# A change to a kernel

A Trainium2 kernel in Tile for eight cores. Each change is traced through the code before it is run; then its result is given, and at the end why.

## The inputs

From the reference program:

~~~python
kernel_name = 'mk_adj_ffn_d1_adj_r2_a4f6fe'
~~~

The reference program's inputs, by name, type and shape, before any split over the cores:

~~~text
x: bfloat16 [32, 256, 128]
adj: bfloat16 [256, 256]
L0_gnn_W1: bfloat16 [256, 128]
L0_gnn_b1: bfloat16 [256]
L0_gnn_g1: bfloat16 [256]
L0_gnn_be1: bfloat16 [256]
L0_gnn_W2: bfloat16 [128, 256]
L0_gnn_b2: bfloat16 [128]
L0_gnn_g2: bfloat16 [128]
L0_gnn_be2: bfloat16 [128]
L0_ffn_Wg: bfloat16 [128, 8]
L0_ffn_bg: bfloat16 [8]
L0_ffn_W1: bfloat16 [8, 128, 256]
L0_ffn_b1: bfloat16 [8, 256]
L0_ffn_W2: bfloat16 [8, 256, 128]
L0_ffn_b2: bfloat16 [8, 128]
~~~

## The kernel

This version passes the check below. Lines that stand in the diff are not repeated here, as marked.

~~~python
import concourse.bass as bass
import concourse.tile as tile
from concourse import mybir
from concourse.replica_groups import (
    PhysicalAddress,
    logical_to_physical_core_id,
    get_dma_mask_from_physical,
)
ACT = mybir.ActivationFunctionType
ALU = mybir.AluOpType
AX = mybir.AxisListType
F32 = mybir.dt.float32
BF16 = mybir.dt.bfloat16
PE = mybir.EngineType.PE
ACTE = mybir.EngineType.Activation
DVE = mybir.EngineType.DVE
POOL = mybir.EngineType.Pool
SP = mybir.EngineType.SP
EPS = 1e-5
E, D, H, P = 8, 128, 256, 128
def input_shard_spec():
    return {"x": (("core_a", "core_b", "hbm"), None, None)}
def kernel(tc: tile.TileContext, ins: dict, outs: list) -> None:
    nc = tc.nc
    out = outs[0]
    x = ins["x"]
    groups = [list(range(8))]
    GT = ((0, 1), (2, 3, 4, 5), (6, 7))
    with (
        tc.sbuf_pool(name="const", bufs=1) as cp,
        tc.sbuf_pool(name="work", bufs=1) as wp,
        tc.sbuf_pool(name="hbuf", bufs=5) as hp,
        tc.psum_pool(name="pacc", bufs=1) as pa,
    ):
        a_sb = cp.tile([P, 2, 256], BF16, name="a_sb")
        nc.scalar.dma_start(out=a_sb[:], in_=ins["adj"].rearrange("(p c) m -> p c m", c=2))
        x_sb = cp.tile([P, 8, D], BF16, name="x_sb")
        xh = [x_sb[:, 4 * h:4 * h + 4] for h in range(2)]
        for hf in range(2):
            nc.sync.dma_start(
                out=xh[hf].rearrange("p (b c) d -> p b c d", c=2),
# ... lines 42 to 63 stand in the diff
        nc.sync.dma_start(out=fb2[:], in_=ins["L0_ffn_b2"][:, :])
# ... lines 65 to 71 stand in the diff
                rank = arm.logical % 8
                if rank == 0:
                    cc.wait_entry_barrier(synchronizes=[g[:] for g in gout])
                    for g in range(3):
                        bs = sorted({t // 2 for t in GT[g]})
                        for j, b in enumerate(bs):
                            nc.sync.dma_start(out=ov[:, 0, b], in_=o_sb[g][:, j * 256:(j + 1) * 256])
                        cc.wait_inc(cc.sems[g], 7 * 8, acquire=[gout[g][:, 1:]])
                        for j, b in enumerate(bs):
                            nc.sync.dma_start(out=ov[:, 1:, b], in_=gout[g][:, 1:, j * 256:(j + 1) * 256])
                else:
                    tgt = logical_to_physical_core_id(arm.logical - rank, arm.node_id_4)
                    pa0 = PhysicalAddress.from_phys(tgt, node_id=arm.node_id_4)
                    mask = get_dma_mask_from_physical(arm.pa.phys, tgt)
                    if bin(mask).count("1") == 16:
                        mask = mask & (0xFF00 if rank % 2 else 0x00FF)
                    assert bin(mask).count("1") == 8
                    for g in range(3):
                        cc.remote_dma(
# ... lines 91 to 98 stand in the diff
    nc.vector.memset(ones_bf[:], 1.0)
    eps_t = cp.tile([P, 1], F32, name="eps_t")
    nc.vector.memset(eps_t[:], EPS)
    junk1 = cp.tile([P, 1], F32, name="junk1")
    nc.scalar.activation(junk1[:], eps_t[:], ACT.Abs_reciprocal_sqrt)
    ident_f = cp.tile([P, P], F32, name="ident_f")
    nc.gpsimd.affine_select(out=ident_f[:], in_=ones[:], pattern=[[-1, P]], compare_op=ALU.is_equal, fill=0.0, base=0, channel_multiplier=1)
    ident = cp.tile([P, P], BF16, name="ident")
# ... lines 107 to 114 stand in the diff
        nc.vector.memset(z[:], 0.0)
    def rowsel(K, name):
# ... lines 117 to 149 stand in the diff
        o = GT[g].index(t)
        nc.tensor.matmul(x1p[g][:, o:o + n], lhsT=ident[:], rhs=src, start=True, stop=False, skip_group_check=True)
    with tc.psum_pool(name="p1", bufs=1) as pp:
        def sm(shape, dt, name):
            return pp.tile(shape, dt, name=name, tag="s", bufs=1)
        def hb(shape, dt, name):
# ... lines 156 to 162 stand in the diff
        def bns(h, i):
            nc.vector.bn_stats(out=lns[h][:, i], in_=xh[h][:, i])
# ... lines 165 to 171 stand in the diff
        ajunk = wp.tile([P, 512], BF16, name="ajunk")
        for c in range(2):
            nc.scalar.activation(ajunk[:, 256 * c:256 * c + 256], a_sb[:, c], ACT.Identity, accum_out=rs[:, c:c + 1])
# ... lines 175 to 199 stand in the diff
        for c in range(2):
            for c2 in range(2):
# ... lines 202 to 271 stand in the diff
                nc.vector.tensor_scalar(out=v[:, k:k + 1], in0=ps[:, k:k + 1], scalar1=ps[:, k:k + 1], scalar2=ps[:, n + k:n + k + 1], op0=ALU.mult, op1=ALU.subtract)
            r = wp.tile([P, n], F32, name=name + "r")
            nc.scalar.activation(r[:], v[:], ACT.Abs_reciprocal_sqrt, bias=eps_t[:, 0:1], scale=-1.0)
            gm = wp.tile([P, n], F32, name=name + "g")
            nc.vector.tensor_tensor(out=gm[:], in0=ps[:, 0:n], in1=gam, op=ALU.mult)
            return r, gm
        ps_g1 = sm([P, 4], F32, "ps_g1")
        nc.tensor.matmul(ps_g1[:], lhsT=gat1[:], rhs=sel1[:], start=True, stop=True)
        r1, gm1 = bn_head(ps_g1, 2, gb[:, 0:2], "b1")
        sc1 = wp.tile([P, 2], F32, name="sc1")
        t0 = wp.tile([P, 1], F32, name="t0")
        nt1 = wp.tile([P, 1], F32, name="nt1")
        nc.vector.scalar_tensor_tensor(out=t0[:], in0=r1[:, 0:1], scalar=gm1[:, 0:1], in1=gb[:, 2:3], op0=ALU.mult, op1=ALU.subtract, reverse1=True)
        nc.vector.tensor_mul(sc1[:], r1[:], gb[:, 0:2])
        nc.vector.scalar_tensor_tensor(out=nt1[:], in0=r1[:, 1:2], scalar=gm1[:, 1:2], in1=gb[:, 3:4], op0=ALU.mult, op1=ALU.subtract)
        rl = [[wp.tile([P, 512], BF16, name=f"rl{k}{q}") for q in range(2)] for k in range(2)]
        nc.scalar.activation(rl[0][0][:], ps_h[0][0][:], ACT.Relu, bias=t0[:], scale=sc1[:, 0:1])
# ... lines 289 to 295 stand in the diff
                nc.tensor.matmul(ps_o[q][:], lhsT=gwt[:, 2 + k], rhs=rl[k][q][:], start=(k == 0), stop=(k == 1))
        so = wp.tile([P, 6], F32, name="so")
        nc.vector.bn_stats(out=so[:], in_=ps_o[0][:])
        nc.scalar.activation(ajunk[:], ps_o[1][:], ACT.Square, accum_out=u_c[:, 3:4])
        nc.vector.bn_aggr(out=u_c[:, 0:2], in_=so[:])
        nc.vector.scalar_tensor_tensor(out=u_c[:, 1:2], in0=u_c[:, 0:1], scalar=u_c[:, 0:1], in1=u_c[:, 1:2], op0=ALU.mult, op1=ALU.add)
# ... lines 302 to 319 stand in the diff
        nc.vector.scalar_tensor_tensor(out=t2[:], in0=r2[:], scalar=gm2[:], in1=gb[:, 5:6], op0=ALU.mult, op1=ALU.subtract, reverse1=True)
        nc.vector.tensor_mul(sc2[:], r2[:], gb[:, 4:5])
        yT = [wp.tile([P, 256], BF16, name=f"yT{i}") for i in range(4)]
        def ymake(i):
            src = ps_o[i // 2][:, (i % 2) * 256:(i % 2) * 256 + 256]
            if i < 2:
                nc.scalar.activation(yT[i][:], src, ACT.Identity, bias=t2[:], scale=sc2[:])
            else:
                nc.vector.tensor_scalar(out=yT[i][:], in0=src, scalar1=sc2[:], scalar2=t2[:], op0=ALU.mult, op1=ALU.add)
# ... lines 329 to 334 stand in the diff
        def st_bn(g, lo, hi):
            for i in range(lo, hi):
                nc.vector.bn_stats(out=ln2[g][:, i], in_=x1p[g][:, i])
        def st_ag(g):
            for i in range(len(GT[g])):
                nc.vector.bn_aggr(out=mv2[g][:, i], in_=ln2[g][:, i])
        ymake(0)
        ymake(2)
        yadd(0)
        ymake(1)
        st_bn(0, 0, 2)
        st_ag(0)
        yadd(2)
        yadd(1)
        nc.scalar.activation(rs2[0][:], mv2[0][:, :, 1], ACT.Abs_reciprocal_sqrt, bias=eps_t[:, 0:1])
        ymake(3)
        yadd(3)
    with tc.psum_pool(name="p2", bufs=1, reuse_waits="tile") as pp:
        def sm(shape, dt, name):
            return pp.tile(shape, dt, name=name, tag="t", bufs=1)
        xT = [wp.tile([P, len(g) * P], BF16, name=f"xT{i}") for i, g in enumerate(GT)]
        maskT = [wp.tile([E, len(g) * P], BF16, name=f"maskT{i}") for i, g in enumerate(GT)]
        mbc = [wp.tile([P, E, len(g) * P], BF16, name=f"mbc{i}") for i, g in enumerate(GT)]
        def rs_pool(g):
# ... lines 359 to 384 stand in the diff
            for i in range(n):
                nc.tensor.transpose(ps_m[:, i], msk[g][:, i], ident[:])
            nc.vector.tensor_copy(maskT[g][:].rearrange("p (i f) -> p i f", i=n), ps_m[:])
        def mask_dma(g, es):
# ... lines 389 to 399 stand in the diff
        steps = []
# ... lines 401 to 407 stand in the diff
            n = 512 // len(es)
            pv = ps1[:].rearrange("p a f -> p (a f)").rearrange("p (j k n) -> p j k n", k=2, n=n)
# ... lines 410 to 422 stand in the diff
                in1=m.unsqueeze(2).to_broadcast([P, len(es), 2, n]), op=ALU.mult)
            hms[s] = hm[:].rearrange("p (j k n) -> p j k n", k=2, n=n)
        def down(s):
            g, es = steps[s]
            for i in range(len(GT[g])):
# ... lines 428 to 483 stand in the diff
~~~

## The check

Each version is built for the chip and then run in the instruction-level simulator with its race detector on. The run must end, and the outputs must be finite and agree with the reference within bounds. A version can fail by a data race, a semaphore race, a deadlock, NaN or inf, wrong values, a read of memory that it has not written, or a refusal by the build. The simulator fills memory that was never written with NaN and refuses most reads of bytes that still belong to an earlier tile. Tile gives a tile its slot at its first write; tiles of one tag take their slots in the order in which the code first writes them, while other ready work may be reordered; a deadlock over slots is found when the kernel is built.

## Change 1, to the kernel above

~~~diff
--- before.py
+++ after.py
@@ -42,22 +42,23 @@
                 in_=x[2 * hf:2 * hf + 2].rearrange("b (p c) d -> p b c d", c=2),
             )
         gw1 = cp.tile([P, 2, D], BF16, name="gw1")
-        nc.scalar.dma_start(out=gw1[:], in_=ins["L0_gnn_W1"].rearrange("(k h) d -> h k d", k=2))
+        nc.sync.dma_start(out=gw1[:], in_=ins["L0_gnn_W1"].rearrange("(k h) d -> h k d", k=2))
         gw2 = cp.tile([P, H], BF16, name="gw2")
-        nc.scalar.dma_start(out=gw2[:], in_=ins["L0_gnn_W2"][:, :])
+        nc.sync.dma_start(out=gw2[:], in_=ins["L0_gnn_W2"][:, :])
         grow = cp.tile([6, P], BF16, name="grow")
         nc.sync.dma_start(out=grow[0:2], in_=ins["L0_gnn_g1"].rearrange("(k h) -> k h", k=2))
         nc.sync.dma_start(out=grow[2:4], in_=ins["L0_gnn_be1"].rearrange("(k h) -> k h", k=2))
         nc.sync.dma_start(out=grow[4:5], in_=ins["L0_gnn_g2"].rearrange("(o d) -> o d", o=1))
         nc.sync.dma_start(out=grow[5:6], in_=ins["L0_gnn_be2"].rearrange("(o d) -> o d", o=1))
-        NW = E * H + E
         w1v = ins["L0_ffn_W1"].rearrange("e d h -> d e h")
-        fw1 = cp.tile([P, NW], BF16, name="fw1")
-        nc.sync.dma_start(out=fw1[:, 0:E * H].rearrange("d (e h) -> d e h", e=E), in_=w1v)
-        nc.sync.dma_start(out=fw1[:, E * H:], in_=ins["L0_ffn_Wg"][:, :])
-        fr0 = cp.tile([P, NW], BF16, name="fr0")
-        nc.sync.dma_start(out=fr0[:, 0:E * H].rearrange("d (e h) -> d e h", e=E), in_=w1v[0:1].to_broadcast([P, E, H]))
-        nc.sync.dma_start(out=fr0[:, E * H:], in_=ins["L0_ffn_Wg"][0:1, :].to_broadcast([P, E]))
+        wg = cp.tile([P, E], BF16, name="wg")
+        nc.sync.dma_start(out=wg[:], in_=ins["L0_ffn_Wg"][:, :])
+        fw1 = cp.tile([P, E * H], BF16, name="fw1")
+        nc.sync.dma_start(out=fw1[:].rearrange("d (e h) -> d e h", e=E), in_=w1v)
+        fr0 = cp.tile([P, E * H], BF16, name="fr0")
+        nc.sync.dma_start(out=fr0[:].rearrange("d (e h) -> d e h", e=E), in_=w1v[0:1].to_broadcast([P, E, H]))
+        bgb = cp.tile([P, E], BF16, name="bgb")
+        nc.sync.dma_start(out=bgb[:], in_=ins["L0_ffn_bg"].rearrange("(o e) -> o e", o=1).to_broadcast([P, E]))
         fw2 = cp.tile([P, E, 2, D], BF16, name="fw2")
         nc.sync.dma_start(out=fw2[:], in_=ins["L0_ffn_W2"].rearrange("e (k h) d -> h e k d", k=2))
         fb2 = cp.tile([E, D], BF16, name="fb2")
@@ -65,7 +66,7 @@
         o_sb = [wp.tile([P, len(g) * D], BF16, name=f"o_sb{i}") for i, g in enumerate(GT)]
         gout = [wp.tile([P, 8, len(g) * D], BF16, name=f"gout{i}") for i, g in enumerate(GT)]
         with tc.manual_schedule(engines={PE, ACTE, DVE}):
-            _body(tc, nc, ins, cp, wp, hp, pa, groups, GT, o_sb, a_sb, x_sb, xh, gw1, gw2, grow, fw1, fr0, fw2, fb2)
+            _body(tc, nc, ins, cp, wp, hp, pa, groups, GT, o_sb, a_sb, x_sb, xh, gw1, gw2, grow, wg, bgb, fw1, fr0, fw2, fb2)
         ov = out.rearrange("(r b) (p c) d -> p r b (c d)", r=8, c=2)
         with tc.collective(replica_groups=groups, shared_outs=[g[:] for g in gout], sems=3) as cc:
             for arm in tc.SwitchCoreId([POOL, SP]):
@@ -91,8 +92,7 @@
                             gout[g][:, rank], o_sb[g][:], remote_sem=cc.sems[g],
                             pid=pa0.pnc, routing_id=pa0.rid, dma_engine_mask=mask,
                         )
-def _body(tc, nc, ins, cp, wp, hp, pa, groups, GT, o_sb, a_sb, x_sb, xh, gw1, gw2, grow, fw1, fr0, fw2, fb2):
-    NW = E * H + E
+def _body(tc, nc, ins, cp, wp, hp, pa, groups, GT, o_sb, a_sb, x_sb, xh, gw1, gw2, grow, wg, bgb, fw1, fr0, fw2, fb2):
     ones = cp.tile([P, P], F32, name="ones")
     nc.vector.memset(ones[:], 1.0)
     ones_bf = cp.tile([P, P], BF16, name="ones_bf")
@@ -107,8 +107,8 @@
     nc.gpsimd.affine_select(out=ident[:], in_=ones_bf[:], pattern=[[-1, P]], compare_op=ALU.is_equal, fill=0.0, base=0, channel_multiplier=1)
     mhalf = cp.tile([P, 4], F32, name="mhalf")
     nc.vector.memset(mhalf[:], -0.5)
-    st_c = wp.tile([P, 6], F32, name="st_c")
-    sg = wp.tile([P, 6], F32, name="sg")
+    st_c = wp.tile([P, 8], F32, name="st_c")
+    sg = wp.tile([P, 8], F32, name="sg")
     u_c = wp.tile([P, 4], F32, name="u_c")
     rsum = wp.tile([P, 2, 4], F32, name="rsum")
     for z in (st_c, sg, u_c, rsum):
@@ -117,33 +117,40 @@
         t = cp.tile([8 * K, K], F32, name=name)
         nc.vector.tensor_reduce(out=t[:], in_=ident_f[0:8 * K, 0:8 * K].rearrange("p (r j) -> p j r", j=K), axis=AX.X, op=ALU.add)
         return t
-    s6 = rowsel(6, "s6")
-    sel1 = cp.tile([48, 4], F32, name="sel1")
+    s8 = rowsel(8, "s8")
+    sel1 = cp.tile([64, 4], F32, name="sel1")
     s4 = rowsel(4, "s4")
     sel2 = cp.tile([32, 2], F32, name="sel2")
-    s2 = wp.tile([48, 2], F32, name="s2")
-    nc.vector.tensor_add(s2[:], s6[:, 0:4:2], s6[:, 1:4:2])
-    nc.vector.tensor_scalar_mul(sel1[:, 1:4:2], s6[:, 4:6], 0.125)
+    s2 = wp.tile([64, 2], F32, name="s2")
+    nc.vector.tensor_reduce(out=s2[:, 0:1], in_=s8[:, 0:4], axis=AX.X, op=ALU.add)
+    nc.vector.tensor_reduce(out=s2[:, 1:2], in_=s8[:, 4:6], axis=AX.X, op=ALU.add)
+    nc.vector.tensor_scalar_mul(sel1[:, 1:4:2], s8[:, 6:8], 0.125)
     nc.vector.tensor_scalar_mul(s4[:, 0:2], s4[:, 0:2], 1.0 / 16)
     nc.vector.tensor_scalar_mul(sel1[:, 0:4:2], s2[:], 1.0 / 8192)
     nc.vector.scalar_tensor_tensor(out=sel2[:], in0=s4[:, 2:4], scalar=1.0 / 8192, in1=s4[:, 0:2], op0=ALU.mult, op1=ALU.add)
+    cm = cp.tile([P, P], BF16, name="cm")
+    nc.gpsimd.tensor_scalar(out=cm[:], in0=ident_f[:], scalar1=1.0 / P, scalar2=None, op0=ALU.subtract)
     esel = cp.tile([E, E, P], BF16, name="esel")
-    nc.vector.tensor_copy(esel[:], ident_f[0:E, 0:E].unsqueeze(2).to_broadcast([E, E, P]))
+    nc.gpsimd.tensor_copy(esel[:], ident_f[0:E, 0:E].unsqueeze(2).to_broadcast([E, E, P]))
     xn2 = [wp.tile([P, len(g), D], BF16, name=f"xn2_{i}") for i, g in enumerate(GT)]
     for t in xn2:
         nc.gpsimd.memset(t[:, :, 0:1], 1.0)
-    st1 = wp.tile([6, P], F32, name="st1")
-    gat1 = wp.tile([48, P], F32, name="gat1")
+    st1 = wp.tile([8, P], F32, name="st1")
+    gat1 = wp.tile([64, P], F32, name="gat1")
     st2 = wp.tile([4, P], F32, name="st2")
     gat2 = wp.tile([32, P], F32, name="gat2")
-    x1p = [pa.tile([P, len(g), D], F32, name=f"x1p{i}") for i, g in enumerate(GT)]
+    x1p = [pa.tile([P, len(g), D], F32, name=f"x1p{i}")[:] for i, g in enumerate(GT[:2])]
+    x1z = pa.tile([P, 2 * D + 8 * E], F32, name="x1z")
+    x1p.append(x1z[:, 0:2 * D].rearrange("p (t d) -> p t d", t=2))
+    zps = x1z[:, 2 * D:].rearrange("p (t e) -> p t e", t=8)
     def tok(t):
         for g, ts in enumerate(GT):
             if t in ts:
                 return x1p[g][:, ts.index(t)]
-    def warm(n):
+    def warm(n, cols=512, dst=None):
+        dst = x1p[1].rearrange("p t d -> p (t d)") if dst is None else dst
         for _ in range(n):
-            nc.tensor.matmul(x1p[2][:].rearrange("p t d -> p (t d)"), lhsT=ones_bf[:], rhs=ones_bf[:].unsqueeze(1).to_broadcast([P, 2, P]), start=True, stop=True, skip_group_check=True)
+            nc.tensor.matmul(dst[:, 0:cols], lhsT=ones_bf[:], rhs=ones_bf[:].unsqueeze(1).to_broadcast([P, cols // P, P]), start=True, stop=True, skip_group_check=True)
     def resid(t, n):
         src = x_sb[:, t:t + n]
         g = [i for i, ts in enumerate(GT) if t in ts][0]
@@ -156,7 +163,6 @@
             return pp.tile(shape, dt, name=name, tag="h", bufs=4)
         mv = [wp.tile([P, 4, 2], F32, name=f"mv{h}") for h in range(2)]
         rstd = [wp.tile([P, 4], F32, name=f"rstd{h}") for h in range(2)]
-        rd = [wp.tile([P, 2, 2], F32, name=f"rd{h}") for h in range(2)]
         nm = [wp.tile([P, 4], F32, name=f"nm{h}") for h in range(2)]
         xs = [[wp.tile([P, D], BF16, name=f"xs{h}_{i}") for i in range(4)] for h in range(2)]
         lns = [wp.tile([P, 4, 6], F32, name=f"lns{h}") for h in range(2)]
@@ -165,7 +171,16 @@
         def bna(h):
             for i in range(4):
                 nc.vector.bn_aggr(out=mv[h][:, i], in_=lns[h][:, i])
-        warm(8)
+        def ln1_scale(h):
+            nc.scalar.activation(rstd[h][:], mv[h][:, :, 1], ACT.Abs_reciprocal_sqrt, bias=eps_t[:, 0:1])
+            nc.vector.scalar_tensor_tensor(out=nm[h][:], in0=mv[h][:, :, 0], scalar=-1.0, in1=rstd[h][:], op0=ALU.mult, op1=ALU.mult)
+        def ln1_tile(h, i, act):
+            sc = rstd[h][:, i:i + 1]
+            if act:
+                nc.scalar.activation(xs[h][i][:], xh[h][:, i], ACT.Identity, bias=nm[h][:, i:i + 1], scale=sc)
+            else:
+                nc.vector.tensor_scalar(out=xs[h][i][:], in0=xh[h][:, i], scalar1=mv[h][:, i, 0:1], scalar2=sc, op0=ALU.subtract, op1=ALU.mult)
+        warm(7)
         a0 = wp.tile([P, 2, 256], BF16, name="a0")
         nc.gpsimd.affine_select(out=a0[:], in_=a_sb[:], pattern=[[1, 2], [-1, 256]], compare_op=ALU.not_equal, fill=0.0, base=0, channel_multiplier=2)
         rs = wp.tile([P, 2], F32, name="rs")
@@ -175,25 +190,35 @@
         for i in range(4):
             bns(0, i)
         bna(0)
-        nc.scalar.activation(rstd[0][:], mv[0][:, :, 1], ACT.Abs_reciprocal_sqrt, bias=eps_t[:, 0:1])
+        bns(1, 0)
+        ln1_scale(0)
         ps_cs = sm([P, 2], F32, "ps_cs")
         av = a0[:].rearrange("p c (q k) -> p c k q", k=2)
         for c in range(2):
             for c2 in range(2):
                 nc.tensor.matmul(ps_cs[:, c:c + 1], lhsT=av[:, c2, c], rhs=ones_bf[:, 0:1], start=(c2 == 0), stop=(c2 == 1))
-        bns(1, 0)
         deg = wp.tile([P, 2], F32, name="deg")
         nc.vector.tensor_add(deg[:], rs[:], ps_cs[:])
         dinv = wp.tile([P, 2], F32, name="dinv")
         nc.scalar.activation(dinv[:], deg[:], ACT.Abs_reciprocal_sqrt, bias=ones[:, 0:1])
+        ln1_tile(0, 0, False)
+        ln1_tile(0, 3, True)
         bns(1, 1)
-        bns(1, 2)
         dd = [wp.tile([P, P], BF16, name=f"dd{c}") for c in range(2)]
         for c in range(2):
             nc.vector.tensor_scalar(out=dd[c][:], in0=ident[:], scalar1=dinv[:, c:c + 1], scalar2=None, op0=ALU.mult)
+        ln1_tile(0, 1, False)
+        bns(1, 2)
         bns(1, 3)
         bna(1)
-        nc.scalar.activation(rstd[1][:], mv[1][:, :, 1], ACT.Abs_reciprocal_sqrt, bias=eps_t[:, 0:1])
+        ps_w = sm([P, 4, P], BF16, "ps_w")
+        for k in range(2):
+            nc.tensor.transpose(ps_w[:, k], gw1[:, k], ident[:])
+            nc.tensor.transpose(ps_w[:, 2 + k], gw2[:, k * P:(k + 1) * P], ident[:])
+        gwt = wp.tile([P, 4, P], BF16, name="gwt")
+        nc.scalar.copy(gwt[:], ps_w[:])
+        gwf = wp.tile([P, 4, P], F32, name="gwf")
+        nc.gpsimd.tensor_copy(gwf[:], gwt[:])
         aw = a_sb[:].rearrange("p c (q k) -> p c k q", k=2)
         ps_at = [hb([P, 2, P], F32, f"ps_at{c}") for c in range(2)]
         at = [wp.tile([P, 256], BF16, name=f"at{c}") for c in range(2)]
@@ -202,70 +227,51 @@
                 nc.tensor.matmul(ps_at[c][:, c2], lhsT=aw[:, c2, c], rhs=dd[c2][:], start=True, stop=(c2 != c))
                 if c2 == c:
                     nc.tensor.matmul(ps_at[c][:, c2], lhsT=ident[:], rhs=dd[c2][:], start=False, stop=True)
-        for c in range(2):
-            nc.scalar.copy(at[c][:].rearrange("p (k q) -> p k q", k=2), ps_at[c][:])
-        def ln1_scale(h):
-            nc.vector.tensor_mul(rd[h][:], rstd[h][:].rearrange("p (b c) -> p b c", c=2), dinv[:].unsqueeze(1).to_broadcast([P, 2, 2]))
-            nc.vector.scalar_tensor_tensor(out=nm[h][:], in0=mv[h][:, :, 0], scalar=-1.0, in1=rd[h][:].rearrange("p b c -> p (b c)"), op0=ALU.mult, op1=ALU.mult)
-        def ln1_tile(h, i, act):
-            sc = rd[h][:].rearrange("p b c -> p (b c)")[:, i:i + 1]
-            if act:
-                nc.scalar.activation(xs[h][i][:], xh[h][:, i], ACT.Identity, bias=nm[h][:, i:i + 1], scale=sc)
-            else:
-                nc.vector.tensor_scalar(out=xs[h][i][:], in0=xh[h][:, i], scalar1=mv[h][:, i, 0:1], scalar2=sc, op0=ALU.subtract, op1=ALU.mult)
-        ln1_scale(0)
-        ln1_tile(0, 0, False)
-        ln1_tile(0, 1, False)
-        ln1_tile(0, 3, True)
+            nc.scalar.activation(at[c][:].rearrange("p (k q) -> p k q", k=2), ps_at[c][:], ACT.Identity, scale=dinv[:, c:c + 1])
         ln1_tile(0, 2, False)
         ln1_scale(1)
         ln1_tile(1, 0, False)
+        ln1_tile(1, 3, True)
         ln1_tile(1, 1, False)
-        ln1_tile(1, 3, True)
         ln1_tile(1, 2, False)
-        ps_w = sm([P, 4, P], BF16, "ps_w")
-        for k in range(2):
-            nc.tensor.transpose(ps_w[:, k], gw1[:, k], ident[:])
-            nc.tensor.transpose(ps_w[:, 2 + k], gw2[:, k * P:(k + 1) * P], ident[:])
-        gwt = wp.tile([P, 4, P], BF16, name="gwt")
-        nc.scalar.copy(gwt[:], ps_w[:])
-        gwf = wp.tile([P, 4, P], F32, name="gwf")
-        nc.gpsimd.tensor_copy(gwf[:], gwt[:])
-        ps_agg = [hb([P, 2, 256], F32, f"ps_agg{h}") for h in range(2)]
-        for h in range(2):
-            for b in range(2):
-                for c in range(2):
-                    nc.tensor.matmul(ps_agg[h][:, b], lhsT=xs[h][2 * b + c][:], rhs=at[c][:], start=(c == 0), stop=(c == 1))
-        aggT = [wp.tile([P, 512], BF16, name=f"aggT{h}") for h in range(2)]
-        nc.scalar.activation(aggT[0][:], ps_agg[0][:].rearrange("p b n -> p (b n)"), ACT.Identity, accum_out=sg[:, 0:1])
-        nc.vector.tensor_scalar(out=aggT[1][:], in0=ps_agg[1][:].rearrange("p b n -> p (b n)"), scalar1=1.0, scalar2=0.0, op0=ALU.mult, op1=ALU.add, accum_out=sg[:, 1:2])
+        ps_gw = sm([P, 16], F32, "ps_gw")
+        nc.tensor.matmul(ps_gw[:, 0:6], lhsT=grow[:], rhs=ident[0:6, 0:6], start=True, stop=True)
+        nc.tensor.matmul(ps_gw[:, 8:16], lhsT=cm[:], rhs=wg[:], start=True, stop=True)
+        aggT = wp.tile([P, 4, 256], BF16, name="aggT")
+        gb = wp.tile([P, 16], F32, name="gb")
+        for b in range(4):
+            ps_agg = hb([P, 256], F32, f"ps_agg{b}")
+            for c in range(2):
+                nc.tensor.matmul(ps_agg[:], lhsT=xs[b // 2][2 * (b % 2) + c][:], rhs=at[c][:], start=(c == 0), stop=(c == 1))
+            if b % 2 == 0:
+                nc.scalar.activation(aggT[:, b], ps_agg[:], ACT.Identity, accum_out=sg[:, b:b + 1])
+            else:
+                nc.vector.tensor_scalar(out=aggT[:, b], in0=ps_agg[:], scalar1=1.0, scalar2=0.0, op0=ALU.mult, op1=ALU.add, accum_out=sg[:, b:b + 1])
+        nc.vector.tensor_copy(gb[:], ps_gw[:])
         ps_h = [[None, None], [None, None]]
         s12 = wp.tile([P, 2, 6], F32, name="s12")
         for q in range(2):
             for k in (1, 0):
                 ps_h[k][q] = hb([P, 512], F32, f"ps_h{k}{q}")
-                nc.tensor.matmul(ps_h[k][q][:], lhsT=gwt[:, k], rhs=aggT[q][:], start=True, stop=True)
-            nc.scalar.activation(ajunk[:], ps_h[0][q][:], ACT.Square, accum_out=st_c[:, 2 + q:3 + q])
+                nc.tensor.matmul(ps_h[k][q][:], lhsT=gwt[:, k], rhs=aggT[:, 2 * q:2 * q + 2].rearrange("p b n -> p (b n)"), start=True, stop=True)
+            nc.scalar.activation(ajunk[:], ps_h[0][q][:], ACT.Square, accum_out=st_c[:, 4 + q:5 + q])
             nc.vector.bn_stats(out=s12[:, q], in_=ps_h[1][q][:])
-        nc.vector.bn_aggr(out=st_c[:, 4:6], in_=s12[:].rearrange("p a s -> p (a s)"))
-        nc.vector.scalar_tensor_tensor(out=st_c[:, 5:6], in0=st_c[:, 4:5], scalar=st_c[:, 4:5], in1=st_c[:, 5:6], op0=ALU.mult, op1=ALU.add)
-        ps_s1 = sm([6, P], F32, "ps_s1")
+        nc.vector.bn_aggr(out=st_c[:, 6:8], in_=s12[:].rearrange("p a s -> p (a s)"))
+        nc.vector.scalar_tensor_tensor(out=st_c[:, 7:8], in0=st_c[:, 6:7], scalar=st_c[:, 6:7], in1=st_c[:, 7:8], op0=ALU.mult, op1=ALU.add)
+        ps_s1 = sm([8, P], F32, "ps_s1")
         nc.tensor.matmul(ps_s1[:], lhsT=sg[:], rhs=gwf[:, 0], start=True, stop=False)
-        warm(2)
+        warm(4, 256)
         nc.tensor.matmul(ps_s1[:], lhsT=st_c[:], rhs=ident_f[:], start=False, stop=True)
         nc.vector.tensor_copy(st1[:], ps_s1[:])
         with tc.collective(replica_groups=groups, shared_outs=[gat1[:]], sems=1) as cc:
             inc = cc.remote_dma_broadcast_einops(gat1[:], st1[:], remote_sem=cc.sems[0], repeat="R p f -> S (R p) f")
             cc.wait_inc(cc.sems[0], inc, acquire=[gat1[:]])
-        ps_g = sm([P, 6], F32, "ps_g")
-        nc.tensor.matmul(ps_g[:], lhsT=grow[:], rhs=ident[0:6, 0:6], start=True, stop=True)
-        gb = wp.tile([P, 6], F32, name="gb")
-        nc.vector.tensor_copy(gb[:], ps_g[:])
-        resid(0, 2)
-        resid(2, 4)
-        fw1p = wp.tile([P, NW], BF16, name="fw1p")
+        fw1p = wp.tile([P, E * H], BF16, name="fw1p")
+        wgc = wp.tile([P, 2 * E], BF16, name="wgc")
+        nc.vector.tensor_copy(wgc[:, 0:E], gb[:, 8:16])
+        nc.vector.tensor_tensor(out=wgc[:, E:], in0=gb[:, 8:16], in1=wgc[:, 0:E], op=ALU.subtract)
         nc.vector.tensor_tensor(out=fw1p[:, 0:1024], in0=fw1[:, 0:1024], in1=fr0[:, 0:1024], op=ALU.subtract)
-        warm(2)
+        warm(4)
         def bn_head(ps, n, gam, name):
             v = wp.tile([P, n], F32, name=name + "v")
             for k in range(n):
@@ -289,7 +295,7 @@
         nc.vector.tensor_scalar(out=rl[1][0][:], in0=ps_h[1][0][:], scalar1=sc1[:, 1:2], scalar2=nt1[:], op0=ALU.mult, op1=ALU.max)
         nc.scalar.activation(rl[0][1][:], ps_h[0][1][:], ACT.Relu, bias=t0[:], scale=sc1[:, 0:1], accum_out=rsum[:, 0, 2:3])
         nc.vector.scalar_tensor_tensor(out=rl[1][1][:], in0=ps_h[1][1][:], scalar=sc1[:, 1:2], in1=nt1[:].to_broadcast([P, 512]), op0=ALU.mult, op1=ALU.max, accum_out=rsum[:, 1, 2:3])
-        warm(3)
+        warm(6)
         ps_o = [hb([P, 512], F32, f"ps_o{q}") for q in range(2)]
         for q in range(2):
             for k in range(2):
@@ -302,18 +308,31 @@
         ps_s2 = sm([4, P], F32, "ps_s2")
         for k in range(2):
             nc.tensor.matmul(ps_s2[:], lhsT=rsum[:, k], rhs=gwf[:, 2 + k], start=(k == 0), stop=False)
+        warm(1, 256)
         nc.tensor.matmul(ps_s2[:], lhsT=u_c[:], rhs=ident_f[:], start=False, stop=True)
         nc.vector.tensor_copy(st2[:], ps_s2[:])
         with tc.collective(replica_groups=groups, shared_outs=[gat2[:]], sems=1) as cc:
             inc = cc.remote_dma_broadcast_einops(gat2[:], st2[:], remote_sem=cc.sems[0], repeat="R p f -> S (R p) f")
             cc.wait_inc(cc.sems[0], inc, acquire=[gat2[:]])
-        nc.vector.tensor_tensor(out=fw1p[:, 1024:NW], in0=fw1[:, 1024:NW], in1=fr0[:, 1024:NW], op=ALU.subtract)
-        nc.sync.dma_start(out=fw1p[0:1, 0:E * H], in_=ins["L0_ffn_b1"].rearrange("(o e) h -> o (e h)", o=1))
-        nc.sync.dma_start(out=fw1p[0:1, E * H:], in_=ins["L0_ffn_bg"].rearrange("(o e) -> o e", o=1))
-        warm(5)
+        nc.vector.tensor_tensor(out=fw1p[:, 1024:], in0=fw1[:, 1024:], in1=fr0[:, 1024:], op=ALU.subtract)
+        nc.sync.dma_start(out=fw1p[0:1, :], in_=ins["L0_ffn_b1"].rearrange("(o e) h -> o (e h)", o=1))
+        xTr = [wp.tile([P, 4, P], BF16, name=f"xTr{h}") for h in range(2)]
+        for h in range(2):
+            ps_xt = hb([P, 4, P], BF16, f"ps_xt{h}")
+            for i in range(4):
+                nc.tensor.transpose(ps_xt[:, i], xh[h][:, i], ident[:])
+            nc.scalar.copy(xTr[h][:], ps_xt[:])
+        resid(0, 2)
         resid(6, 2)
+        def zadd(t, lhsT):
+            for j in range(2):
+                nc.tensor.matmul(zps[:, t], lhsT=lhsT, rhs=wgc[:, j * E:(j + 1) * E], start=False, stop=False, skip_group_check=True)
+        for t in range(8):
+            zadd(t, xTr[t // 4][:, t % 4])
         ps_g2 = sm([P, 2], F32, "ps_g2")
         nc.tensor.matmul(ps_g2[:], lhsT=gat2[:], rhs=sel2[:], start=True, stop=True)
+        warm(4, 256)
+        resid(2, 4)
         r2, gm2 = bn_head(ps_g2, 1, gb[:, 4:5], "b2")
         sc2 = wp.tile([P, 1], F32, name="sc2")
         t2 = wp.tile([P, 1], F32, name="t2")
@@ -329,6 +348,8 @@
         def yadd(i):
             for c in range(2):
                 nc.tensor.matmul(tok(2 * i + c), lhsT=yT[i][:, c * P:(c + 1) * P], rhs=ident[:], start=False, stop=False, skip_group_check=True)
+            for c in range(2):
+                zadd(2 * i + c, yT[i][:, c * P:(c + 1) * P])
         mv2 = [wp.tile([P, len(g), 2], F32, name=f"mv2_{i}") for i, g in enumerate(GT)]
         rs2 = [wp.tile([P, len(g)], F32, name=f"rs2_{i}") for i, g in enumerate(GT)]
         ln2 = [wp.tile([P, len(g), 6], F32, name=f"ln2_{i}") for i, g in enumerate(GT)]
@@ -359,26 +380,22 @@
             ve = wp.tile([P, len(GT[g])], F32, name=f"ve{g}")
             nc.vector.tensor_scalar_add(ve[:], mv2[g][:, :, 1], EPS)
             nc.gpsimd.tensor_tensor(out=rs2[g][:], in0=ve[:], in1=mhalf[:, 0:len(GT[g])], op=ALU.pow)
-        def ln2_apply(g):
-            n = len(GT[g])
-            ps_x = sm([P, n, P], BF16, f"ps_x{g}")
-            for i in range(n):
-                nc.vector.tensor_scalar(out=xn2[g][:, i, 1:], in0=x1p[g][:, i, 1:], scalar1=mv2[g][:, i, 0:1], scalar2=rs2[g][:, i:i + 1], op0=ALU.subtract, op1=ALU.mult)
-                nc.tensor.transpose(ps_x[:, i], xn2[g][:, i], ident[:])
-            nc.vector.tensor_copy(xT[g][:].rearrange("p (i f) -> p i f", i=n), ps_x[:])
-        sc_ps, msk = {}, {}
-        def gate_mm(g):
-            n = len(GT[g])
-            sc_ps[g] = sm([P, n, E], F32, f"ps_gt{g}")
-            for i in range(n):
-                nc.tensor.matmul(sc_ps[g][:, i], lhsT=xT[g][:, i * P:(i + 1) * P], rhs=fw1p[:, E * H:], start=True, stop=True)
+        msk, top, sco = {}, {}, {}
+        zs = wp.tile([P, 8, E], F32, name="zs")
+        def gate_score(g, part):
+            n, t = len(GT[g]), GT[g][0]
+            if part == 0:
+                sco[g] = wp.tile([P, n, E], F32, name=f"sco{g}")
+                nc.vector.tensor_tensor(out=sco[g][:], in0=zs[:, t:t + n], in1=rs2[g][:].unsqueeze(2).to_broadcast([P, n, E]), op=ALU.mult)
+            else:
+                nc.vector.tensor_tensor(out=sco[g][:], in0=sco[g][:], in1=bgb[:].unsqueeze(1).to_broadcast([P, n, E]), op=ALU.add)
         def gate_top(g):
             n = len(GT[g])
-            top = wp.tile([P, n, 8], F32, name=f"top{g}")
+            top[g] = wp.tile([P, n, 8], F32, name=f"top{g}")
             msk[g] = wp.tile([P, n, E], BF16, name=f"mask{g}")
             for i in range(n):
-                nc.vector.max(out=top[:, i], in_=sc_ps[g][:, i])
-            nc.vector.tensor_tensor(out=msk[g][:], in0=sc_ps[g][:], in1=top[:, :, 1:2].to_broadcast([P, n, E]), op=ALU.is_ge)
+                nc.vector.max(out=top[g][:, i], in_=sco[g][:, i])
+            nc.vector.tensor_tensor(out=msk[g][:], in0=sco[g][:], in1=top[g][:, :, 1:2].to_broadcast([P, n, E]), op=ALU.is_ge)
         def gate_T(g):
             n = len(GT[g])
             ps_m = sm([E, n, P], BF16, f"ps_m{g}")
@@ -389,11 +406,12 @@
             n = len(GT[g]) * P
             for e in es:
                 nc.sync.dma_start(out=mbc[g][:, e], in_=maskT[g][e:e + 1, :].unsqueeze(1).to_broadcast([1, P, n]))
-        def mask_pe(g, e):
-            ps_b = sm([P, 2, 256], F32, f"ps_b{g}{e}")
-            for j in range(2):
+        def mask_pe(g, e, n):
+            w = len(GT[g]) * P
+            ps_b = sm([P, n, w], F32, f"ps_b{g}{e}")
+            for j in range(n):
                 nc.tensor.matmul(ps_b[:, j], lhsT=esel[:, e + j], rhs=maskT[g][:], start=True, stop=True)
-            nc.vector.tensor_copy(mbc[g][:, e:e + 2], ps_b[:])
+            nc.scalar.copy(mbc[g][:, e:e + n], ps_b[:])
         def bias2(g):
             for i in range(len(GT[g])):
                 nc.tensor.matmul(x1p[g][:, i], lhsT=maskT[g][:, i * P:(i + 1) * P], rhs=fb2[:], start=False, stop=False, skip_group_check=True)
@@ -401,7 +419,7 @@
         for g, ts in enumerate(GT):
             w = 1 if len(ts) == 4 else 2
             steps += [(g, tuple(range(e, e + w))) for e in range(0, E, w)]
-        hgs, hms = {}, {}
+        hgs, hms, pss, xcp = {}, {}, {}, []
         def up(s):
             g, es = steps[s]
             ps1 = pp.tile([P, 2, 512], F32, name=f"ps1_{s}", tag="b", bufs=2)
@@ -410,13 +428,11 @@
             for j, e in enumerate(es):
                 for k in range(2):
                     nc.tensor.matmul(pv[:, j, k], lhsT=fw1p[:, e * H + k * P:e * H + (k + 1) * P], rhs=xT[g][:], start=True, stop=True)
-            hg = hp.tile([P, 1024], BF16, name="hg", tag="hg")
-            nc.scalar.activation(hg[:], ps1[:].rearrange("p a f -> p (a f)"), ACT.Gelu)
-            hgs[s] = hg
+            pss[s] = ps1
         def mul(s):
             g, es = steps[s]
             n = 512 // len(es)
-            hm = hp.tile([P, 1024], BF16, name="hm", tag="hm")
+            hm = hp.tile([P, 1024], BF16, name="hm", tag="hm", bufs=4)
             m = mbc[g][:, es[0]:es[-1] + 1]
             nc.vector.tensor_tensor(
                 out=hm[:].rearrange("p (j k n) -> p j k n", k=2, n=n), in0=hgs[s][:].rearrange("p (j k n) -> p j k n", k=2, n=n),
@@ -428,56 +444,92 @@
                 for j, e in enumerate(es):
                     for k in range(2):
                         nc.tensor.matmul(x1p[g][:, i], lhsT=hms[s][:, j, k, i * P:(i + 1) * P], rhs=fw2[:, e, k], start=False, stop=(e == E - 1 and k == 1), skip_group_check=True)
-        ln2_apply(0)
-        gate_mm(0)
+        def ln2_norm(g, i):
+            nc.vector.tensor_scalar(out=xn2[g][:, i, 1:], in0=x1p[g][:, i, 1:], scalar1=mv2[g][:, i, 0:1], scalar2=rs2[g][:, i:i + 1], op0=ALU.subtract, op1=ALU.mult)
+        def ln2_T(g, eng):
+            n = len(GT[g])
+            ps_x = sm([P, n, P], BF16, f"ps_x{g}")
+            for i in range(n):
+                nc.tensor.transpose(ps_x[:, i], xn2[g][:, i], ident[:])
+            eng(xT[g][:].rearrange("p (i f) -> p i f", i=n), ps_x[:])
+        def gelu(s):
+            g, es = steps[s]
+            hg = hp.tile([P, 1024], BF16, name="hg", tag="hg", bufs=7)
+            nc.scalar.activation(hg[:], pss[s][:].rearrange("p a f -> p (a f)"), ACT.Gelu)
+            hgs[s] = hg
+        def evac(g):
+            nc.scalar.copy(o_sb[g][:], x1p[g].rearrange("p t d -> p (t d)"))
+        vcopy, acopy = nc.vector.tensor_copy, nc.scalar.copy
+        ln2_norm(0, 0)
+        ln2_norm(0, 1)
+        ln2_T(0, lambda o, i: xcp.append((o, i)))
+        nc.vector.tensor_copy(zs[:], zps)
+        gate_score(0, 0)
+        vcopy(*xcp.pop())
+        gate_score(0, 1)
+        gate_top(0)
         up(0)
+        gelu(0)
         st_bn(1, 0, 2)
-        gate_top(0)
+        gate_T(0)
+        mask_dma(0, range(4, E))
+        up(1)
+        mask_pe(0, 0, 2)
+        gelu(1)
         st_bn(1, 2, 4)
-        gate_T(0)
-        mask_dma(0, range(4, 8))
         st_ag(1)
         rs_pool(1)
-        mask_pe(0, 0)
-        up(1)
-        mask_pe(0, 2)
+        mask_pe(0, 2, 2)
+        up(2)
+        gelu(2)
         bias2(0)
         mul(0)
-        ln2_apply(1)
-        up(2)
         down(0)
-        gate_mm(1)
-        mul(1)
-        gate_top(1)
-        up(3)
-        down(1)
-        gate_T(1)
-        mask_dma(1, range(E))
-        bias2(1)
-        mul(2)
-        up(4)
-        down(2)
         st_bn(2, 0, 2)
         st_ag(2)
         rs_pool(2)
+        up(3)
+        gelu(3)
+        gate_score(1, 0)
+        ln2_norm(1, 0)
+        gate_score(1, 1)
+        ln2_norm(1, 1)
+        gate_top(1)
+        ln2_norm(1, 2)
+        ln2_norm(1, 3)
+        gate_T(1)
+        mask_dma(1, range(1, E))
+        mul(1)
+        ln2_T(1, acopy)
+        down(1)
+        up(4)
+        gelu(4)
+        mask_pe(1, 0, 1)
+        mul(2)
+        down(2)
+        up(5)
+        gelu(5)
+        bias2(1)
         mul(3)
-        up(5)
         down(3)
-        nc.vector.tensor_copy(o_sb[0][:], x1p[0][:].rearrange("p t d -> p (t d)"))
-        ln2_apply(2)
-        gate_mm(2)
+        evac(0)
+        gate_score(2, 0)
+        ln2_norm(2, 0)
+        gate_score(2, 1)
+        ln2_norm(2, 1)
+        gate_top(2)
         for s in range(4, 16):
             mul(s)
-            if s == 4:
-                gate_top(2)
+            down(s)
             if s + 2 < 16:
                 up(s + 2)
-            down(s)
+                gelu(s + 2)
+            if s == 4:
+                ln2_T(2, vcopy)
             if s == 5:
                 gate_T(2)
                 mask_dma(2, range(E))
             if s == 6:
                 bias2(2)
-            if s == 11:
-                nc.vector.tensor_copy(o_sb[1][:], x1p[1][:].rearrange("p t d -> p (t d)"))
-        nc.scalar.copy(o_sb[2][:], x1p[2][:].rearrange("p t d -> p (t d)"))
+        evac(1)
+        nc.scalar.copy(o_sb[2][:], x1p[2].rearrange("p t d -> p (t d)"))
~~~

### Trace

1. The hunks, in order.
- Loads: gw1 and gw2 move to the sync queue. Wg leaves fw1/fr0 for its own tile `wg` [128,8]. `bgb` holds the gate bias broadcast. fw1/fr0 shrink to 2048 columns.
- `_body` takes wg and bgb.
- st_c and sg go from 6 to 8 columns.
- Selectors: s8 [64,8], sel1 [64,4], s2 [64,2]; new `cm` and `esel` on gpsimd; st1 [8,P], gat1 [64,P].
- PSUM: x1p[2] becomes columns 0:256 of `x1z` [128,320], with `zps` in columns 256:320. `warm` now targets x1p[1].
- LN1: rd is removed, and dinv moves into the `at` evacuation as its scale.
- `ps_w` moves earlier. `ps_gw` [P,16] replaces ps_g. Four ps_agg tiles of tag "h" replace two.
- Statistics shift to columns 4..7; `wgc` is new.
- Second collective: `ps_xt`, `xTr`, `zadd`; the resid calls are reordered.
- yadd gains zadd.
- p2: gate_score reads `zs`; mask_pe takes a width and copies on ScalarE; hg has 7 slots and hm 4; the step schedule is rewritten.

2. Loads. All tiles are BF16 like before, so no cast is newly asked of a sync DMA. `wg[:]` is written before the `cm` matmul reads it, `bgb` before gate_score part 1. fw1p is subtracted in 0:1024 and 1024:2048, then row 0 is written by one 2048-element DMA. Every byte has a writer.

3. Selectors. The s8 input is ident_f[0:64,0:64] seen as (r j) with j=8, so s8[8r+j, j]=1. s2 column 0 sums rows 0..3 and column 1 sums rows 4,5; `sel1[:, 0:4:2]` places them at columns 0 and 2 over 8192. `sel1[:, 1:4:2]` takes rows 6,7 times 0.125. bn_head with n=2 wants means in 0:2 and second moments in 2:4. sg fills 0..3, Square fills 4,5, and bn_aggr fills 6:8. This agrees. The gather is 8 cores times 8 rows, which is 64 rows of gat1.

4. PSUM space. pa: 1 KiB, 2 KiB and 1280 bytes, one bank each, three in all. p1: "s" one bank, "h" four. p2: "t" one bank, "b" two tiles of 4 KiB, four banks. Both phases total eight. The widest "t" tile is ps_b for g=1, [P,1,512] F32, exactly 2 KiB.

5. Do the written bits serve zps? `resid(6, 2)` has start=True on x1z, which clears bits over the whole 2 KiB bank, as the Trainium skill's PSUM page states. zadd(t) then writes with start=False: j=0 overwrites, j=1 adds. Later yadd(i) adds to both regions. warm only touches x1p[1], whose start=True resid(2,4) comes after the last warm. No later start=True hits x1z, so the sums survive.

6. Is the score right? `cm` is I - 1/128; 127/128 and -1/128 are exact in BF16. cm.T @ wg is wg minus its column mean, so x·wgc equals (x-mu)·wg. The second half of wgc carries the BF16 remainder. Multiplying by rs2 and adding bgb gives the gate logit. xTr holds x transposed for tiles t=0..7, and yT slices match the token order used by yadd.

7. LN1 and `at`. ps_at[c] has source node 2q+c on partition q, so `scale=dinv[:, c:c + 1]` belongs to that node; xs then needs only rstd, and nm uses rstd. The product is unchanged.

8. "h" slots, if they come free in the order of first writes: at0:0, at1:1, agg0:2, agg1:3, agg2:0, agg3:1, h10:2, h00:3, h11:0, h01:1, o0:2, o1:3, xt0:0, xt1:1. No cycle.

9. "s" slot, one buffer: ps_cs, ps_w, ps_gw, ps_s1, and so on. ps_w [P,4,P] BF16 fills bytes 0..1023 of the bank, is copied to gwt, and gives way to ps_gw. Which bytes of ps_gw are written? `ps_gw[:, 0:6]` covers bytes 0..23 and `ps_gw[:, 8:16]` covers bytes 32..63. Columns 6 and 7, bytes 24..31, have no writer.

10. Who reads them? `nc.vector.tensor_copy(gb[:], ps_gw[:])` reads all 16 columns on all 128 partitions, bytes 24..31 included. Those bytes were last written by the ps_w transposes. start=True clears bits over the bank but writes no data outside its output. No memset or third matmul stands between. So this copy reads bytes that still belong to the earlier tile. gb[:, 6:8] is never used afterwards (0:2, 2:3, 3:4, 4:5, 5:6 and 8:16 are), so values would be harmless, but the read itself is what the simulator refuses.

11. p2 order. "t": ps_x0, ps_m0, ps_b00, ps_b02, ps_m1, ps_x1, ps_b10, ps_x2, ps_m2. ps_x0 is copied by the popped closure before gate_top(0), ahead of ps_m0. ps_m1 is freed by a VectorE copy ahead of mul(1); ps_x1 by a ScalarE copy ahead of gelu(4). Each reader is queued without needing a later PE write.

12. "b": up(2) needs gelu(0), up(4) needs gelu(2); at s=4, up(6) needs gelu(4), already issued; last, up(15) at s=13 needs gelu(13) from s=11. hg has at most about four live of seven, hm at most two of four. mul(4) reads mbc[1] e=0 from mask_pe(1,0,1) and the rest from mask_dma(1, 1..7). bias2(g) comes after ln2_norm of g, so the normalisation sees clean residuals. ln2_T(2) at s=4 precedes up(12) at s=10.

13. Weighing. Statistics, bank sharing, gating algebra and slot cycles all close. The gap of two columns in ps_gw does not: it is read on every schedule, before the first collective. The forecast is a refused read at the gb copy. The remaining doubt is whether the read check works at a granularity that sees the 8-byte gap.

Verdict before the run: it reads memory that it has not written, or goes out of bounds (chance of passing: 13 in 100).

### Result

The version read memory that it had not written, or went out of bounds.

~~~text
concourse.bass_interp.WorkerFailure: Worker process crashed during simulation: 1 (exit code 1), 2 (exit code 1), 3 (exit code 1), 4 (exit code 1), 5 (exit code 1), 6 (exit code 1), 7 (exit code 1), 8 (exit code 1)
Worker 1 raised RuntimeError: Attempt to read data for psum tensor ps_gw_286 (id: 8) accessed memory that's potentially conflicting with
- ps_w_258 (line 161, id: 5)
(The other workers' errors are in this exception's `raised`, and on stderr.)
~~~

## Trying a fix

Steps 9 and 10 of the trace found this fault. The message's `ps_gw_286` is the tile that `nc.vector.tensor_copy(gb[:], ps_gw[:])` reads whole, and `ps_w_258` is the earlier tile of the one-slot tag "s" that still owns columns 6 and 7. The read has to skip those two columns.

~~~diff
--- before.py
+++ after.py
@@ -248,5 +248,6 @@
             else:
                 nc.vector.tensor_scalar(out=aggT[:, b], in0=ps_agg[:], scalar1=1.0, scalar2=0.0, op0=ALU.mult, op1=ALU.add, accum_out=sg[:, b:b + 1])
-        nc.vector.tensor_copy(gb[:], ps_gw[:])
+        nc.vector.tensor_copy(gb[:, 0:6], ps_gw[:, 0:6])
+        nc.vector.tensor_copy(gb[:, 8:16], ps_gw[:, 8:16])
         ps_h = [[None, None], [None, None]]
         s12 = wp.tile([P, 2, 6], F32, name="s12")
~~~

The two copies read bytes 0 to 23 and 32 to 63 of `ps_gw`, exactly what its two matmuls write, and the printed users of `gb` touch only columns 0:6 and 8:16. Slots and space totals stay as they were, and both copies precede `ps_s1`. VectorE gains one small instruction. The remaining risk is a second fault hidden behind the first, in the rewritten schedule of the last phase or in the sums kept in `zps`. Chance of passing: 85 in 100.

The patched version passed the check.

The run confirms that, with columns 6 and 7 skipped, no second fault shows in the check; the patched version was not run on a chip. The patch cures the fault: the stale bytes are no longer read. It gives up nothing of the change, at the price of one more VectorE copy. Columns 6 and 7 of `gb` now stay unwritten, and no printed line reads them.

## Why change 1 failed

The checker's rule decides: most reads, this copy's among them, may not touch bytes that still belong to an earlier tile of the slot. The Trainium skill's PSUM page adds that `start=True` clears written bits over the bank, not data, so it does not fill the gap. Before the change, `ps_g` was [P, 6] and one matmul wrote all six columns that the copy read.

On a chip, columns 6 and 7 of `gb` would merely hold old bits. The readers of `gb` that are printed use 0:6 and 8:16, none of them 6:8, so only the checker objects; a chip run of the failing version was not run.

The trace in hindsight. The forecast was right, and steps 9 and 10 decided it. Two details are wrong, and neither bears on the result. Step 12 says that mul(4) reads e=0 of mbc[1] "and the rest": step 4 of `steps` is (1, (0,)), so mul(4) reads only e=0, and the slices that `mask_dma(1, range(1, E))` fills are read by mul(5) to mul(11). Step 11 calls what is popped for ps_x0 a closure: `xcp` holds the pair of operands, and `vcopy(*xcp.pop())` makes the copy. The result settles the doubt in step 13: the check sees an 8-byte gap.

To carry over. When results of several matmuls are gathered in one PSUM tile of a reused tag, add up the columns written and compare them with the columns the evacuating copy reads; a padding gap that the copy covers is a read of the earlier tile's bytes, or of bytes never written where no earlier tile reached. The same holds for any tile that is filled in pieces and read whole.
